# A change to a kernel

A Trainium2 kernel in raw Bass. Each change is traced through the code before it is run; then its result is given, and at the end why.

## The inputs

The reference program's inputs, by name, type and shape:

~~~text
x: float32 [1354, 256]
adj: float32 [1354, 1354]
L0_gnn_Wq: float32 [256, 256]
L0_gnn_bq: float32 [256]
L0_gnn_Wk: float32 [256, 256]
L0_gnn_bk: float32 [256]
L0_gnn_Wv: float32 [256, 256]
L0_gnn_bv: float32 [256]
L1_gnn_W_sa: float32 [256, 256]
L1_gnn_a_sa: float32 [1, 512]
L1_gnn_W_gcnb: float32 [256, 256]
L1_gnn_b_gcnb: float32 [256]
L1_gnn_Wa: float32 [1, 512]
L1_gnn_ba: float32 [1]
L1_gnn_Wb: float32 [1, 512]
L1_gnn_bb: float32 [1]
L2_gnn_W: float32 [256, 256]
L2_gnn_b: float32 [256]
L3_gnn_W: float32 [256, 256]
L3_gnn_U: float32 [256, 256]
~~~

## The kernel

This version passes the check below. Parts that the changes do not touch are left out, as marked.

~~~python
from contextlib import ExitStack
import concourse.bass as bass
from concourse import mybir
ALU = mybir.AluOpType
ACT = mybir.ActivationFunctionType
AX_X = mybir.AxisListType.X
F32 = mybir.dt.float32
F32R = mybir.dt.float32r
BF16 = mybir.dt.bfloat16
P = 128
N = 1354
D = 256
C = D // P
NB = -(-N // P)
LAST = N - (NB - 1) * P
W = D + 2
WA = D + 4
BANK = 512
PER = BANK // P
NG = -(-NB // PER)
# ... lines 21 to 25 left out
RING = 3
LEAD = 8
EPS = 1e-5
TINY = 2.0 ** -60
HALF_SCALE = 0.5 * D ** -0.5
def rows(b):
    return LAST if b == NB - 1 else P
def blocks(g):
    return range(g * PER, min((g + 1) * PER, NB))
def last_of(g):
    return blocks(g)[-1] + 1
class Banks:
    def __init__(self, scores, shifts, moved, values, sums):
        self.scores, self.shifts, self.moved, self.values, self.sums = scores, shifts, moved, values, sums
B0 = Banks([0, 1], [2, 3], [3, 7], [6, 5], [4, 5, 6, 7])
B3 = Banks([4, 5], [6, 7], [6, 7], [1, 2], [0, 1, 2, 3])
TURNED = [[2, 4] * 5 + [2], [3, 7] * 4 + [3, 2, 3], [7, 3] * 4 + [7, 6, 7], [3, 4] * 4 + [3, 0, 3]]
XB_BANKS, XA_BANKS = [4, 5, 6, 7], [0, 1, 2, 3]
# ... lines 44 to 47 left out
def graph_layers_kernel(nc, x, adjT, wq, wk, wvT, wsa, wgcn, w2, w3, w3T, u3T, asa, cols, rws, eye, out):
    with ExitStack() as ctx:
        def sb(name, shape, dt=F32, home=ctx):
            return home.enter_context(nc.sbuf_tensor(name, shape, dt))
# ... lines 52 to 57 left out
        x_sb = sb("x_sb", [P, NB, D])
        adjT_sb = sb("adjT_sb", [P, NB, N])
        big_hi, big_lo = sb("big_hi", [P, NB * W], F32R), sb("big_lo", [P, NB * W], F32R)
        mid_hi, mid_lo = sb("mid_hi", [P, NB * C * P], F32R), sb("mid_lo", [P, NB * C * P], F32R)
        with ExitStack() as early:
            p_hi, p_lo = sb("p_hi", [P, RING, BANK], F32R, early), sb("p_lo", [P, RING, BANK], F32R, early)
        more = sb("more", [P, 2 * RING, BANK])
        with ExitStack() as early:
            v_hi, v_lo = sb("v_hi", [P, NB, W], F32R, early), sb("v_lo", [P, NB, W], F32R, early)
# ... lines 67 to 70 left out
        sb("v_home", [P, 2 * NB * W])
        with ExitStack() as early:
            asa_sb = sb("asa_sb", [P, 2, D], F32, early)
        nz = sb("nz", [P, N + 2], BF16)
        s_sb = sb("s_sb", [P, SLOTS, BANK])
        m_sb = sb("m_sb", [P, 2, BANK])
        wa_hi, wa_lo = sb("wa_hi", [P, C, WA], F32R), sb("wa_lo", [P, C, WA], F32R)
# ... lines 78 to 83 stand in the diff
        z_buf = sb("z_buf", [P, 4, D])
        x_stats = sb("x_stats", [P, NB, 6])
        mr_all = sb("mr_all", [P, NB, 2])
# ... lines 87 to 104 left out
        deg = sb("deg", [P, NB])
        rdeg = sb("rdeg", [P, NB])
        hT = [t[:, 0:C * N].rearrange("p (c n) -> p c n", c=C) for t in (big_hi, big_lo)]
        g = [t[:, :].rearrange("p (b w) -> p b w", w=W) for t in (big_hi, big_lo)]
        tT = [t[:, 0:C * N].rearrange("p (c n) -> p c n", c=C) for t in (mid_hi, mid_lo)]
        hb = [t[:, :].rearrange("p (b c n) -> p b c n", c=C, n=P) for t in (mid_hi, mid_lo)]
# ... lines 111 to 117 stand in the diff
        vb = m_sb[:, :, :].rearrange("p u (h d) -> p (u h) d", d=D)
        bv_row, b2_row, bg_row, bab = rows_sb[:, 0:D], rows_sb[:, D:2 * D], rows_sb[:, 2 * D:3 * D], rows_sb[:, 3 * D:]
        bq_col, bk_col = cols_sb[:, 0, :], cols_sb[:, 1, :]
# ... lines 121 to 138 left out
        ps = ctx.enter_context(nc.psum_tensor("ps", [P, 8, BANK], F32))
# ... lines 140 to 143 left out
        cols_in, ident_in, w_in, wv_in, lw_in, row_in = (sem(n) for n in ("cols_in", "ident_in", "w_in", "wv_in", "lw_in",
                                                                          "row_in"))
        wsa_in, wg_in, w2_in, w3_in, asa_in = (sem(n) for n in ("wsa_in", "wg_in", "w2_in", "w3_in", "asa_in"))
        x_in, a_in = sems("x_in", NG), sems("a_in", 6)
        out_sent, pads_set, consts_set, prep_v = sem("out_sent"), sem("pads_set"), sem("consts_set"), sem("prep_v")
        gq_mm, rcol_mm, bcol_mm, uw_mm, gram_mm = (sem(n) for n in ("gq_mm", "rcol_mm", "bcol_mm", "uw_mm", "gram_mm"))
        rcol_set, bqk_set, uw_set, gram_set, wlr_set, wext_set = (
            sem(n) for n in ("rcol_set", "bqk_set", "uw_set", "gram_set", "wlr_set", "wext_set"))
        whi, wlo = sems("whi", 7), sems("wlo", 7)
        st, mv, veps, rstd, ln = (sem(n) for n in ("st", "mv", "veps", "rstd", "ln"))
        zd, zt, hhi, hlo = (sem(n) for n in ("zd", "zt", "hhi", "hlo"))
        x_add = sems("x_add", 4)
# ... lines 156 to 160 left out
        phi, pf, plo, agg = sem("phi"), sems("pf", 2), sem("plo"), sems("agg", 2)
        bv_add, rinv_set = sem("bv_add"), sems("rinv_set", 2)
        idle_set = sem("idle_set")
        nz_set, nz_sum, rdeg_set = sem("nz_set"), sem("nz_sum"), sem("rdeg_set")
# ... lines 165 to 167 left out
        ahi, alo, alo_odd, xb_mm, xa_mm = sem("ahi"), sem("alo"), sem("alo_odd"), sem("xb_mm"), sem("xa_mm")
        summed, masked, leaky_done, e_hi, e_f, e_lo = (
            sem(n) for n in ("summed", "masked", "leaky_done", "e_hi", "e_f", "e_lo"))
        zz_set, zz_max, t2_set, ez_set, al_set, ral_set, t2_scaled = (
            sem(n) for n in ("zz_set", "zz_max", "t2_set", "ez_set", "al_set", "ral_set", "t2_scaled"))
        rs_set, rsi_set, sal_set, joined, th_set = (sem(n) for n in ("rs_set", "rsi_set", "sal_set", "joined", "th_set"))
        p2_mm, biased, h2hi, h2lo, mask2, agg2 = (sem(n) for n in ("p2_mm", "biased", "h2hi", "h2lo", "mask2", "agg2"))
        eye_add, w_set, tot_add, tot_mm = sem("eye_add"), sem("w_set"), sem("tot_add"), sem("tot_mm")
        def wait(eng, s, value):
            if value > 0:
                eng.wait_ge(s, value)
# ... lines 179 to 184 left out
        def _(sp):
            def weight(dst, src, signal):
                sp.dma_start(dst, src.rearrange("(c p) n -> p c n", p=P)).then_inc(signal, 16)
            def x_part(b0, b1, signal):
                sp.dma_start(x_sb[:, b0:b1, :],
                             x[b0 * P:b1 * P, :].rearrange("(b p) d -> p b d", p=P)).then_inc(signal, 16)
            def adj_part(gi, j0, j1, signal):
                at_ = slice(gi * BANK, gi * BANK + CW[gi])
                sp.dma_start(adjT_sb[:, j0:j1, at_], adjT[:, j0:j1, at_]).then_inc(signal, 16)
            sp.dma_start(cols_sb[:, :, :], cols).then_inc(cols_in, 16)
            x_part(0, 4, x_in[0])
# ... lines 196 to 203 stand in the diff
            sp.wait_ge(pads_set, 1)
            sp.dma_start(x_sb[0:LAST, NB - 1, :], x[(NB - 1) * P:N, :]).then_inc(x_in[2], 16)
            adj_part(0, 0, 3, a_in[0])
            adj_part(0, 3, 6, a_in[1])
            adj_part(0, 6, 9, a_in[2])
            adj_part(0, 9, NB, a_in[3])
            sp.dma_start(rows_sb[:, :], rws.partition_broadcast(P)).then_inc(row_in, 16)
            weight(raw_a[:, :, 0:D], wsa, wsa_in)
# ... lines 212 to 217 stand in the diff
            weight(raw_a[:, :, 0:D], w2, w2_in)
            sp.wait_ge(wlo[3], 1)
            weight(raw_b[:, :, 0:D], w3, w3_in)
            for b in range(NB):
                sp.wait_ge(x_add[3], b + 1)
                sp.dma_start(out[b * P:b * P + rows(b), :], x_sb[0:rows(b), b, :]).then_inc(out_sent, 16)
            sp.wait_ge(out_sent, 16 * NB)
        @block.gpsimd
        def _(pool):
            pool.memset(x_sb[64:P, NB - 1, :], 0.0).then_inc(pads_set, 1)
            pool.wait_ge(pads_set, 1)
            pool.memset(mhalf[:, :], -0.5).then_inc(consts_set, 1)
# ... lines 230 to 244 stand in the diff
                                   ALU.add).then_inc(bv_add, 1)
            for gi in range(NG):
# ... lines 247 to 252 left out
            def sides(gi):
                b0, b1 = blocks(gi)[0], last_of(gi)
                pool.wait_ge(sx_set, b1)
                pool.tensor_scalar(right[:, b0:b1], sx[:, b0:b1, 0], TINY, None, ALU.mult).then_inc(right_set, 1)
                pool.tensor_tensor(ext[:, b0:b1, :], sx[:, b0:b1, 2:4], bab.unsqueeze(1).broadcast_to((P, b1 - b0, 2)),
                                   ALU.add).then_inc(right_set, 1)
            def adj_lo(n):
                pool.wait_ge(ahi, n + 1)
                wait(pool, xb_mm, n - 2)
                pool.tensor_tensor(ring(at[1], n), adj_tile(n), f(ring(at[0], n)), ALU.subtract).then_inc(alo_odd, 1)
            def plus_half(b):
                pool.wait_ge(zd, NB + b + 1)
                pool.tensor_scalar(x_sb[0:rows(b), b, :], x_sb[0:rows(b), b, :], 0.5, None, ALU.add).then_inc(half_add, 1)
# ... lines 266 to 288 left out
            def plus_eye(b):
                r, n = rows(b), (b // PER) * NB + b
                pool.wait_ge(mask2, n + 1)
                pool.tensor_tensor(adjT_sb[0:r, b, b * P:b * P + r], adjT_sb[0:r, b, b * P:b * P + r], ident[0:r, 0:r],
                                   ALU.add).then_inc(eye_add, 1)
# ... lines 294 to 307 left out
            def add_total(n):
                gi, j = n // NB, n % NB
                pool.wait_ge(w_set, n + 1)
                if j:
                    wait(pool, tot_add, 10 * gi + j - 1)
                    r = total[0:rows(j), gi % 2, 0:CW[gi]]
                    pool.tensor_tensor(r, r, slot3(n), ALU.add).then_inc(tot_add, 1)
# ... lines 315 to 317 left out
        def _(act):
            def split(k, dst, src, scale=1.0):
                act.activation(dst, src, ACT.Copy, scale=scale).then_inc(whi[k], 1)
            def z(b, layer):
                act.wait_ge(ln, NG * layer + b // PER + 1)
                wait(act, zt, NB * layer + b - 3)
                act.activation(z_buf[:, b % 4, :], x_sb[:, b, :], ACT.Identity, bias=mr_all[:, b, 0:1],
                               scale=mr_all[:, b, 1:2]).then_inc(zd, 1)
            def h_hi(b, layer):
                act.wait_ge(zt, NB * layer + b + 1)
                if layer == 1 and b == 0:
                    act.wait_ge(s_mm[0], NT)
                if layer == 2 and b == 0:
                    act.wait_ge(xb_mm, NT)
                act.activation(h_block(b, layer)[0], turned(b, layer)[:, :, 0:rows(b)], ACT.Relu).then_inc(hhi, 1)
            def t_hi_part(gi, a):
                for m, bank in enumerate((B3 if a else B0).moved):
                    dst = tT[0][:, m, gi * BANK:gi * BANK + CW[gi]]
                    act.wait_ge(t_mm[a], 2 * gi + m + 1)
                    if a:
                        act.activation(dst, ps[:, bank, 0:CW[gi]], ACT.Copy, scale=TINY).then_inc(t_hi[a], 1)
                    else:
                        act.activation(dst, ps[:, bank, 0:CW[gi]], ACT.Identity, bias=bqk[:, m:m + 1]).then_inc(t_hi[a], 1)
            def values(b, a):
                bank = (B3 if a else B0).values[b % 2]
                act.wait_ge(v_mm[a], b + 1)
                dst = v3[0:rows(b), b, :] if a else v_hi[0:rows(b), b, 0:D]
                act.activation(dst, ps[0:rows(b), bank, 0:D], ACT.Copy).then_inc(vhi[a], 1)
            def exps(n):
                act.wait_ge(s_sub[0], n + 1)
# ... lines 348 to 357 stand in the diff
                act.activation(g[0][0:rows(b), b, :], ps[0:rows(b), bank, 0:W], ACT.Copy).then_inc(ghi, 1)
            def h1_hi(b):
                act.wait_ge(h_mm, b + 1)
                bank = ITEMS.index(("h", b)) % 2
                act.activation(sx[0:rows(b), b, :], ps[0:rows(b), bank, D:WA], ACT.Copy).then_inc(sx_set, 1)
                act.activation(v_hi[0:rows(b), b, 0:D], ps[0:rows(b), bank, 0:D], ACT.Copy).then_inc(h1hi, 1)
            def lay_left(gi):
# ... lines 365 to 390 stand in the diff
            values(1, 0)
            z(6, 0)
            for s in range(NB):
                if 1 <= s and s + 4 < NB:
                    h_hi(s + 4, 0)
# ... lines 396 to 398 left out
                    z(s + 7, 0)
                if s == 6:
# ... lines 401 to 413 stand in the diff
                    act.wait_ge(t_mm[0], 2 * NG)
                    split(2, wa_hi[:, :, :], raw_a[:, :, :])
                if s == 17:
                    act.wait_ge(wext_set, 2)
# ... lines 418 to 422 left out
                if 37 <= s < 41:
                    h_hi(s - 37, 1)
# ... lines 425 to 429 left out
            def adj_hi(n):
                wait(act, xb_mm, n - 2)
                if n < RING:
                    act.wait_ge(h_mm, 2 * n + 2)
                act.activation(ring(at[0], n), adj_tile(n), ACT.Copy).then_inc(ahi, 1)
            def sums(n):
# ... lines 436 to 438 left out
                wait(act, e_lo, n - 5)
                act.activation(sum1(n), left[0:rows(j), gi, 0:CW[gi]], ACT.Identity,
                               bias=right[0:rows(j), j:j + 1]).then_inc(summed, 1)
            def exp1(n):
                act.wait_ge(leaky_done, n + 1)
                wait(act, xa_mm, n - 2)
                act.activation(ring(p_hi, n), sum1(n), ACT.Exp, scale=-1.0 / TINY).then_inc(e_hi, 1)
                act.activation(sum1(n), sum1(n), ACT.Exp, scale=-1.0 / TINY).then_inc(e_f, 1)
            def gates_exp(gi):
                b0, b1 = blocks(gi)[0], last_of(gi)
                act.wait_ge(zz_max, gi + 1)
                act.activation(ez[:, b0:b1, :], zz[:, b0:b1, :], ACT.Exp, scale=-1.0).then_inc(ez_set, 1)
            def scale_b(gi):
                act.wait_ge(ral_set, gi + 1)
                for b in blocks(gi):
                    u, r = t2[0:rows(b), gi % 2, b % PER, :], rows(b)
                    act.wait_ge(t2_set, b + 1)
                    act.activation(u, u, ACT.Copy, scale=ral[0:r, b, 1:2]).then_inc(t2_scaled, 1)
            def tanh(gi):
                for b in blocks(gi):
                    u = t2[0:rows(b), gi % 2, b % PER, :]
                    act.wait_ge(joined, b + 1)
# ... lines 461 to 507 left out
            for k in range(LEAD, NT + LEAD):
# ... lines 509 to 522 left out
                if 27 <= k < 31:
                    z(k - 27, 2)
                if 35 <= k < 39:
# ... lines 526 to 531 stand in the diff
                act.activation(v_hi[0:rows(b), b, 0:D], vb[0:rows(b), b % 4, :], ACT.Copy).then_inc(h2hi, 1)
            tanh(2)
            h_hi(4, 2)
            h_hi(5, 2)
# ... lines 536 to 541 left out
            h_hi(6, 2)
            values2(1)
            h_hi(7, 2)
# ... lines 545 to 557 left out
            act.wait_ge(gram_set, 1)
# ... lines 559 to 585 left out
            def exp3(n):
                gi, j = n // NB, n % NB
                act.wait_ge(s_sub[1], n + 1)
                if j == 0:
                    wait(act, tot_mm, gi - 1)
# ... lines 591 to 595 left out
        def _(dve):
            def split_lo(k, dst, src, hi, scale=None):
# ... lines 598 to 600 left out
                else:
                    dve.scalar_tensor_tensor(out=dst, in0=src, scalar=scale, in1=f(hi), op0=ALU.mult,
                                             op1=ALU.subtract).then_inc(wlo[k], 1)
            def stats(b, layer):
                if layer:
                    dve.wait_ge(x_add[layer - 1], b + 1)
                    dve.wait_ge(zd, NB * (layer - 1) + b + 1)
                dve.bn_stats(x_stats[:, b, :], x_sb[:, b, :]).then_inc(st, 1)
# ... lines 609 to 614 stand in the diff
                dve.scalar_tensor_tensor(out=lo, in0=turned(b, layer)[:, :, 0:rows(b)], scalar=0.0, in1=f(hi), op0=ALU.max,
                                         op1=ALU.subtract).then_inc(hlo, 1)
            def t_lo_part(gi, a):
                for m, bank in enumerate((B3 if a else B0).moved):
                    at_ = slice(gi * BANK, gi * BANK + CW[gi])
                    dve.wait_ge(t_hi[a], 2 * gi + m + 1)
                    if a:
                        dve.scalar_tensor_tensor(out=tT[1][:, m, at_], in0=ps[:, bank, 0:CW[gi]], scalar=TINY,
                                                 in1=f(tT[0][:, m, at_]), op0=ALU.mult, op1=ALU.subtract).then_inc(
                                                     t_lo[a], 1)
                    else:
                        dve.scalar_tensor_tensor(out=tT[1][:, m, at_], in0=ps[:, bank, 0:CW[gi]], scalar=bqk[:, m:m + 1],
                                                 in1=f(tT[0][:, m, at_]), op0=ALU.add, op1=ALU.subtract).then_inc(
                                                     t_lo[a], 1)
            def values_lo(b):
                r, bank = rows(b), B0.values[b % 2]
                dve.wait_ge(vhi[0], b + 1)
                dve.tensor_scalar(r_all[0:r, b:b + 1], ps[0:r, bank, D:D + 1], bqc[0:r, 0:1], None, ALU.add)
                dve.tensor_tensor(v_lo[0:r, b, 0:D], ps[0:r, bank, 0:D], f(v_hi[0:r, b, 0:D]), ALU.subtract).then_inc(vlo, 1)
            def add(n):
                gi, j = n // NB, n % NB
# ... lines 636 to 643 stand in the diff
                                  ALU.add).then_inc(s_add[0], 1)
            def top(gi, a, op):
                k = len(blocks(gi))
                bank = (B3 if a else B0).shifts[gi % 2]
# ... lines 648 to 651 left out
                if a == 0:
                    r = r_all[:, gi * PER:gi * PER + k]
                    dve.wait_ge(mx_red[0], gi + 1)
                    dve.tensor_tensor(mxr[:, gi % 2, 0:k], mxr[:, gi % 2, 0:k], r, ALU.add).then_inc(mx_sum, 1)
                    dve.wait_ge(mx_sum, gi + 1)
                    dve.tensor_tensor(mx[:, gi % 2, 0:k], mxr[:, gi % 2, 0:k], r, ALU.subtract).then_inc(mx_set[0], 1)
            def running(n, a, op):
# ... lines 659 to 662 left out
                m, mine = m_sb[0:rows(j), gi % 2, 0:CW[gi]], slot3 if a else slot
                if j == 1:
                    wait(dve, mt_mm[a], gi - 1)
# ... lines 666 to 669 left out
            def shift(n, a):
                gi, j = n // NB, n % NB
                bank, mine = (B3 if a else B0).shifts[gi % 2], slot3 if a else slot
                dve.wait_ge(mb_mm[a], gi + 1)
                dve.wait_ge(s_max[a], 10 * (gi + 1))
                dve.tensor_tensor(mine(n), mine(n), ps[0:rows(j), bank, 0:CW[gi]], ALU.subtract).then_inc(s_sub[a], 1)
            def weights_lo(n):
# ... lines 677 to 689 stand in the diff
                for b in blocks(gi):
                    r, bank = rows(b), B0.sums[b % PER]
                    dve.reciprocal(rinv[0:r, b:b + 1], ps[0:r, bank, D:D + 1]).then_inc(rinv_set[0], 1)
                for b in blocks(gi):
                    r, bank = rows(b), B0.sums[b % PER]
                    dve.wait_ge(rinv_set[0], b + 1)
                    dve.scalar_tensor_tensor(out=x_sb[0:r, b, :], in0=ps[0:r, bank, 0:D], scalar=rinv[0:r, b:b + 1],
                                             in1=x_sb[0:r, b, :], op0=ALU.mult, op1=ALU.add).then_inc(x_add[0], 1)
            def g_lo(b):
                r, bank = rows(b), ITEMS.index(("g", b)) % 2
                dve.wait_ge(ghi, b + 1)
                dve.tensor_tensor(g[1][0:r, b, :], ps[0:r, bank, 0:W], f(g[0][0:r, b, :]), ALU.subtract).then_inc(glo, 1)
# ... lines 702 to 706 left out
            dve.memset(m_sb[:, :, :], 0.0).then_inc(idle_set, 1)
# ... lines 708 to 722 left out
            def first_stats(gi):
                dve.wait_ge(x_in[gi], 32 if gi == NG - 1 else 16)
                for b in blocks(gi):
                    stats(b, 0)
# ... lines 727 to 733 stand in the diff
            dve.tensor_scalar(raw_b[:, :, D:D + 1], ps[:, 6, 0:C].unsqueeze(2), HALF_SCALE, None,
                              ALU.mult).then_inc(rcol_set, 1)
            h_lo(0, 0)
            dve.wait_ge(bcol_mm, 1)
            dve.tensor_scalar(bqk[:, :], ps[:, 5, 0:C], HALF_SCALE, None, ALU.mult)
            dve.tensor_scalar(bqc[:, :], ps[:, 5, C:C + 1], HALF_SCALE, None, ALU.mult).then_inc(bqk_set, 1)
# ... lines 740 to 745 stand in the diff
            t_lo_part(0, 0)
            h_lo(4, 0)
# ... lines 748 to 750 left out
            def weights1():
# ... lines 752 to 754 left out
                for c in range(C):
                    for s in range(2):
                        wait(dve, wlr_set, 2 * c + s)
                        dve.tensor_tensor_reduce(z_junk, raw_a[:, c, 0:D], asa_sb[:, 1 - s, :], 1.0, 0.0, ALU.mult, ALU.add,
                                                 wlr[:, c, s:s + 1]).then_inc(wlr_set, 1)
                dve.wait_ge(wlr_set, 4)
                dve.tensor_copy(raw_a[:, :, D:D + 2], wlr[:, :, :]).then_inc(wext_set, 1)
            for s in range(NB):
                if 1 <= s and s + 4 < NB:
                    h_lo(s + 4, 0)
                add(s)
# ... lines 766 to 773 stand in the diff
                    t_lo_part(1, 0)
                if s == 9:
                    t_lo_part(2, 0)
            def weights1_b():
                dve.wait_ge(wlo[1], 1)
                dve.tensor_copy(raw_b[:, :, D:D + 1], cols_sb[:, 2, :].unsqueeze(2))
                dve.tensor_copy(raw_b[:, :, D + 1:W], cols_sb[:, 4, :].unsqueeze(2)).then_inc(wext_set, 1)
            for s in range(NB, NT + LAG - 1):
                if s == NB:
                    weights1_b()
# ... lines 784 to 801 stand in the diff
                    split_lo(3, wb_lo[:, :, :], raw_b[:, :, :], wb_hi[:, :, :])
                for b0, first in ((0, 27), (4, 38)):
                    if first <= s < first + 4:
                        stats(b0 + s - first, 1)
                    if first < s <= first + 4:
                        aggr(b0 + s - first - 1, 1)
                if 38 <= s < 42:
                    h_lo(s - 38, 1)
                if 39 <= s < 43:
                    g_lo(s - 39)
                if s == 45:
                    dve.wait_ge(nz_sum, NB)
                    dve.reciprocal(rdeg[:, :], deg[:, :]).then_inc(rdeg_set, 1)
            def adj_lo(n):
                dve.wait_ge(ahi, n + 1)
                wait(dve, xb_mm, n - 2)
                dve.tensor_tensor(ring(at[1], n), adj_tile(n), f(ring(at[0], n)), ALU.subtract).then_inc(alo, 1)
            def mask(n):
                dve.wait_ge(summed, n + 1)
                dve.scalar_tensor_tensor(out=sum1(n), in0=adj_tile(n), scalar=0.0, in1=sum1(n), op0=ALU.is_equal,
                                         op1=ALU.add).then_inc(masked, 1)
# ... lines 823 to 826 left out
            def e_lo_part(n):
                dve.wait_ge(e_f, n + 1)
                wait(dve, xa_mm, n - 2)
                dve.tensor_tensor(ring(p_lo, n), sum1(n), f(ring(p_hi, n)), ALU.subtract).then_inc(e_lo, 1)
            def sums_b(gi):
                dve.wait_ge(xb_mm, NB * (gi + 1))
                dve.wait_ge(right_set, 2 * (gi + 1))
                for b in blocks(gi):
                    r, bank = rows(b), XB_BANKS[b % PER]
                    dve.tensor_tensor(zz[0:r, b, :], ps[0:r, bank, D:W], ext[0:r, b, :], ALU.add).then_inc(zz_set, 1)
                    if gi == 2:
                        dve.wait_ge(x_add[1], b % PER + 1)
                    dve.tensor_tensor(t2[0:r, gi % 2, b % PER, :], ps[0:r, bank, 0:D], bg_row[0:r, :],
                                      ALU.add).then_inc(t2_set, 1)
                b0, b1 = blocks(gi)[0], last_of(gi)
                dve.wait_ge(zz_set, b1)
                dve.tensor_scalar(zz[:, b0:b1, :], zz[:, b0:b1, :], -87.0, None, ALU.max).then_inc(zz_max, 1)
            def gates(gi):
                b0, b1 = blocks(gi)[0], last_of(gi)
                dve.wait_ge(ez_set, gi + 1)
                dve.tensor_scalar(ez[:, b0:b1, :], ez[:, b0:b1, :], 1.0, None, ALU.add).then_inc(al_set, 1)
                dve.wait_ge(al_set, gi + 1)
                dve.reciprocal(ral[:, b0:b1, :], ez[:, b0:b1, :]).then_inc(ral_set, 1)
            def join(gi):
                b0, b1 = blocks(gi)[0], last_of(gi)
                dve.wait_ge(xa_mm, NB * (gi + 1))
                for b in blocks(gi):
                    r, bank = rows(b), XA_BANKS[b % PER]
                    dve.tensor_scalar(rs1[0:r, b:b + 1], ps[0:r, bank, D:D + 1], EPS, None, ALU.add).then_inc(rs_set, 1)
                dve.wait_ge(rs_set, b1)
                dve.reciprocal(rsi[:, b0:b1], rs1[:, b0:b1]).then_inc(rsi_set, 1)
                dve.wait_ge(rsi_set, gi + 1)
                dve.wait_ge(ral_set, gi + 1)
                dve.tensor_tensor(sal[:, b0:b1], ral[:, b0:b1, 0], rsi[:, b0:b1], ALU.mult).then_inc(sal_set, 1)
# ... lines 861 to 1053 left out
        def _(pe):
            def turn(b, layer):
                pe.wait_ge(zd, NB * layer + b + 1)
                wait(pe, hlo, NB * layer + turned_before(b, layer) if turned_before(b, layer) else 0)
                for c in range(C):
                    ins = pe.transpose(turned(b, layer)[:, c, :], z_buf[:, b % 4, c * P:(c + 1) * P], ident[:, :])
                ins.then_inc(zt, 1)
            def weight_product(bank, lhsT, rhs):
                for m in range(C):
                    for c in range(C):
                        ins = pe.matmul(ps[:, bank, m * D:(m + 1) * D], lhsT[:, c, m * P:(m + 1) * P], rhs[:, c, :],
                                        start=(c == 0), stop=(c == C - 1))
                return ins
# ... lines 1067 to 1078 left out
            def values(b, a):
# ... lines 1080 to 1082 left out
                if a:
                    wait(pe, vhi[1], b - 1)
                else:
                    wait(pe, vlo, b - 1)
                n = D if a else W
                project(ps[0:rows(b), bank, 0:n], b, layer, (wb_hi, wb_lo), n).then_inc(v_mm[a], 1)
            def make_t(gi, a):
                layer = 3 if a else 0
                pe.wait_ge(hlo, NB * layer + last_of(gi))
                for m, bank in enumerate((B3 if a else B0).moved):
                    wait(pe, t_lo[a], 2 * (gi - 1) + m + 1)
# ... lines 1094 to 1099 left out
            def score(n, a):
                gi, j = n // NB, n % NB
                banks, layer = (B3, 3) if a else (B0, 0)
                pe.wait_ge(t_lo[a], 2 * gi + 2)
                pe.wait_ge(hlo, NB * layer + (max(j + 1, 8) if a else j + 1))
                wait(pe, s_add[a], n - 1)
# ... lines 1106 to 1111 left out
            def turn_max(gi, a):
# ... lines 1113 to 1118 left out
                for b in blocks(gi):
                    k = b % PER
                    ins = pe.transpose(ps[:, bank, k * P:(k + 1) * P], m_sb[:, gi % 2, k * P:(k + 1) * P], ident[:, :])
                ins.then_inc(mt_mm[a], 1)
            def spread_max(gi, a):
                bank = (B3 if a else B0).shifts[gi % 2]
                pe.wait_ge(mx_set[a], gi + 1)
                for b in blocks(gi):
                    k = b % PER
# ... lines 1128 to 1137 stand in the diff
                    pe.matmul(out_ap, left_[0][0:k, n % RING, mine], right_[1][0:k, j, 0:cols_], start=False, stop=False)
                before_lo()
                for b in blocks(gi):
                    mine = slice((b % PER) * P, (b % PER) * P + rows(b))
                    ins = pe.matmul(ps[0:rows(b), banks[b % PER], 0:cols_], left_[1][0:k, n % RING, mine],
                                    right_[0][0:k, j, 0:cols_], start=False, stop=(j == NB - 1))
                return ins
            def aggregate0(n):
                gi = n // NB
                pe.wait_ge(phi, n + 1)
                if n == 0:
# ... lines 1149 to 1185 stand in the diff
                score(s, 0)
                if s + 2 < NB:
                    values(s + 2, 0)
# ... lines 1189 to 1206 left out
            def project_g(b):
# ... lines 1208 to 1210 left out
                project(ps[0:rows(b), bank, 0:W], b, 1, (wb_hi, wb_lo), W).then_inc(g_mm, 1)
# ... lines 1212 to 1216 left out
            def lay_left(gi):
                bank = item("left", gi)
                pe.wait_ge(sx_set, last_of(gi))
# ... lines 1220 to 1223 left out
            for s in range(NB, NT + LAG):
# ... lines 1225 to 1233 left out
                if s == 36:
                    pe.wait_ge(s_sub[0], 2 * NB)
                    pe.wait_ge(x_add[0], 2 * PER)
                    turn(0, 1)
                    turn(1, 1)
                if 38 <= s < 42:
                    project_g(s - 38)
                if s in (39, 40):
                    turn(s - 37, 1)
                if s == 46:
                    turn(4, 1)
                if s == 47:
                    turn(5, 1)
            def aggregate_b(n):
                gi = n // NB
                pe.wait_ge(ahi, n + 1)
                pe.wait_ge(glo, n % NB + 1)
# ... lines 1251 to 1260 stand in the diff
                pe.wait_ge(h1lo, n % NB + 1)
                if n == 0:
# ... lines 1263 to 1271 stand in the diff
            turn(7, 1)
            project_g(6)
# ... lines 1274 to 1282 left out
            turn(8, 1)
# ... lines 1284 to 1299 left out
            for k in range(LEAD, NT + LEAD):
# ... lines 1301 to 1303 left out
                if k == 35:
                    pe.wait_ge(t2_set, 8)
                    pe.wait_ge(joined, 8)
                    turn(0, 2)
                    turn(1, 2)
                if k == 37:
                    turn(2, 2)
                if k == 38:
# ... lines 1312 to 1322 stand in the diff
            def aggregate2(n):
                gi, j = n // NB, n % NB
                pe.wait_ge(mask2, n + 1)
                pe.wait_ge(h2lo, j + 1)
                if n == 0:
                    pe.wait_ge(joined, NB)
# ... lines 1329 to 1332 left out
                if n == 2 * NB:
                    pe.wait_ge(x_add[2], PER)
# ... lines 1335 to 1358 left out
            for n in range(6, NT):
                aggregate2(n)
                if 2 * NB + 1 <= n < 2 * NB + 5:
                    pe.wait_ge(x_add[2], PER if n == 2 * NB + 1 else 2 * PER)
                    turn(n - 2 * NB - 1, 3)
                if n == 2 * NB + 8:
                    pe.wait_ge(wlo[6], 1)
                    pe.wait_ge(x_add[2], 2 * PER)
# ... lines 1367 to 1369 left out
            def aggregate3(n):
# ... lines 1371 to 1376 left out
                if n % NB == 0:
                    wait(pe, x_add[3], last_of(gi - 1) if gi else 0)
# ... lines 1379 to 1451 left out
~~~

## The check

Each version is built for the chip and then run in the instruction-level simulator with its race detector on. The run must end, and the outputs must be finite and agree with the reference within bounds. A version can fail by a data race, a semaphore race, a deadlock, NaN or inf, wrong values, a read of memory that it has not written, or a refusal by the build. The simulator fills memory that was never written with NaN and refuses most reads of bytes that still belong to an earlier tile.

## Change 1, to the kernel above

~~~diff
--- before.py
+++ after.py
@@ -78,6 +78,7 @@
         wb_hi, wb_lo = sb("wb_hi", [P, C, W], F32R), sb("wb_lo", [P, C, W], F32R)
         raw_a, raw_b = sb("raw_a", [P, C, WA]), sb("raw_b", [P, C, W])
         gram = sb("gram", [P, C, D])
+        w3T_sb, u3T_sb = sb("w3T_sb", [P, C, D]), sb("u3T_sb", [P, C, D])
         rows_sb = sb("rows_sb", [P, 3 * D + 2])
         cols_sb = sb("cols_sb", [P, 6, C])
         ident = sb("ident", [P, P])
@@ -111,7 +112,7 @@
         at = [t[:, 0:RING * BANK].rearrange("p (r n) -> p r n", r=RING) for t in (mid_hi, mid_lo)]
         def staged(k):
             return s_sb[:, k, :].rearrange("p (c n) -> p c n", c=C)
-        w3T_sb, u3T_sb, uw, wq_sb, wk_sb = (staged(k) for k in (8, 9, 10, 11, 12))
+        wq_sb, wk_sb = staged(11), staged(12)
         bq_rep = s_sb[:, 14, 0:C * P].rearrange("p (c n) -> p c n", c=C)
         left = s_sb[:, 0:3, :]
         t2 = s_sb[:, 3:7, :].rearrange("p (u h) (b d) -> p u (h b) d", u=2, d=D)
@@ -196,8 +197,6 @@
             weight(wq_sb, wq, w_in)
             weight(wk_sb, wk, w_in)
             sp.dma_start(ident[:, :], eye).then_inc(ident_in, 16)
-            weight(w3T_sb, w3T, lw_in)
-            weight(u3T_sb, u3T, lw_in)
             x_part(4, 8, x_in[1])
             weight(raw_b[:, :, 0:D], wvT, wv_in)
             x_part(8, NB - 1, x_in[2])
@@ -212,6 +211,8 @@
             sp.dma_start(asa_sb[:, :, :], asa.partition_broadcast(P)).then_inc(asa_in, 16)
             adj_part(1, 0, NB, a_in[4])
             adj_part(2, 0, NB, a_in[5])
+            weight(w3T_sb[:, :, :], w3T, lw_in)
+            weight(u3T_sb[:, :, :], u3T, lw_in)
             sp.wait_ge(wlo[1], 1)
             weight(raw_b[:, :, 0:D], wgcn, wg_in)
             sp.wait_ge(wlo[2], 1)
@@ -230,15 +231,12 @@
             pool.wait_ge(consts_set, 1)
             def norm(layer, gi):
                 b0, b1 = blocks(gi)[0], last_of(gi)
-                pool.wait_ge(mv, NB * layer + b1)
-                pool.tensor_scalar(mr_all[:, b0:b1, 1], mr_all[:, b0:b1, 1], EPS, None, ALU.add)
-                pool.tensor_scalar(mr_all[:, b0:b1, 0], mr_all[:, b0:b1, 0], -1.0, None, ALU.mult).then_inc(veps, 1)
                 pool.wait_ge(veps, NG * layer + gi + 1)
                 pool.tensor_tensor(mr_all[:, b0:b1, 1], mr_all[:, b0:b1, 1], mhalf[:, 0:1].broadcast_to((P, b1 - b0)),
                                    ALU.pow).then_inc(rstd, 1)
                 pool.wait_ge(rstd, NG * layer + gi + 1)
-                pool.tensor_tensor(mr_all[:, b0:b1, 0], mr_all[:, b0:b1, 0], mr_all[:, b0:b1, 1],
-                                   ALU.mult).then_inc(ln, 1)
+                pool.scalar_tensor_tensor(out=mr_all[:, b0:b1, 0], in0=mr_all[:, b0:b1, 0], scalar=-1.0,
+                                          in1=mr_all[:, b0:b1, 1], op0=ALU.mult, op1=ALU.mult).then_inc(ln, 1)
             def add_bv(b):
                 pool.wait_ge(zd, b + 1)
                 pool.tensor_tensor(x_sb[0:rows(b), b, :], x_sb[0:rows(b), b, :], bv_row[0:rows(b), :],
@@ -348,10 +346,17 @@
                 wait(act, agg[0], n - 2)
                 act.activation(ring(p_hi, n), slot(n), ACT.Exp, scale=2.0).then_inc(phi, 1)
                 act.activation(slot(n), slot(n), ACT.Exp, scale=2.0).then_inc(pf[0], 1)
+            def nonzero(k):
+                wait(act, nz_sum, k)
+                if k == 0:
+                    act.wait_ge(wext_set, 1)
+                    for part in a_in:
+                        act.wait_ge(part, 16)
+                act.activation(nz[0:rows(k), 0:N], adjT_sb[0:rows(k), k, :], ACT.Sign).then_inc(nz_set, 1)
             def degree(k):
                 u = nz[0:rows(k), 0:N]
                 act.wait_ge(nz_set, k + 1)
-                act.activation(u, u, ACT.Copy, accum_out=deg[0:rows(k), k:k + 1]).then_inc(nz_sum, 1)
+                act.activation(u, u, ACT.Square, accum_out=deg[0:rows(k), k:k + 1]).then_inc(nz_sum, 1)
             def g_hi(b):
                 act.wait_ge(g_mm, b + 1)
                 bank = ITEMS.index(("g", b)) % 2
@@ -365,26 +370,17 @@
                 act.wait_ge(left_mm, gi + 1)
                 bank = ITEMS.index(("left", gi)) % 2
                 act.activation(left[:, gi, 0:CW[gi]], ps[:, bank, 0:CW[gi]], ACT.Copy, scale=TINY).then_inc(left_set, 1)
-            z(0, 0)
-            z(1, 0)
             act.wait_ge(gq_mm, 1)
             split(0, wa_hi[:, :, 0:D], ps[:, 3, :].rearrange("p (c n) -> p c n", c=C), HALF_SCALE)
-            z(2, 0)
-            h_hi(0, 0)
-            z(3, 0)
-            h_hi(1, 0)
-            h_hi(2, 0)
-            h_hi(3, 0)
-            act.wait_ge(uw_mm, 1)
-            act.activation(uw, ps[:, 1, :].rearrange("p (c n) -> p c n", c=C), ACT.Copy).then_inc(uw_set, 1)
+            for b in range(4):
+                h_hi(b, 0)
+            act.wait_ge(zd, 4)
             z(4, 0)
             act.wait_ge(wv_in, 16)
             act.wait_ge(rcol_set, 1)
             split(1, wb_hi[:, :, :], raw_b[:, :, :])
             act.wait_ge(bqk_set, 1)
             t_hi_part(0, 0)
-            act.wait_ge(gram_mm, 1)
-            act.activation(gram[:, :, :], ps[:, 0, :].rearrange("p (c n) -> p c n", c=C), ACT.Copy).then_inc(gram_set, 1)
             h_hi(4, 0)
             z(5, 0)
             values(0, 0)
@@ -401,13 +397,14 @@
                     t_hi_part(1, 0)
                 if s == 9:
                     t_hi_part(2, 0)
-                if 6 <= s:
-                    degree(s - 6)
             for s in range(NB, NT + 13):
                 if s >= 13:
                     exps(s - 13)
-                if 6 <= s < NB + 6:
-                    degree(s - 6)
+                if 13 <= s < 13 + 2 * NB:
+                    if (s - 13) % 2:
+                        degree((s - 13) // 2)
+                    else:
+                        nonzero((s - 13) // 2)
                 if s == 14:
                     act.wait_ge(wext_set, 1)
                     act.wait_ge(wsa_in, 16)
@@ -526,6 +523,14 @@
                     h_hi(k - 35, 2)
                 if k >= 39:
                     z(4 + k - 39, 2)
+                if k == 36:
+                    act.wait_ge(uw_mm, 1)
+                    act.activation(gram[:, :, :], ps[:, 4, :].rearrange("p (c n) -> p c n", c=C),
+                                   ACT.Copy).then_inc(uw_set, 1)
+                if k == 39:
+                    act.wait_ge(gram_mm, 1)
+                    act.activation(gram[:, :, :], ps[:, 5, :].rearrange("p (c n) -> p c n", c=C),
+                                   ACT.Copy).then_inc(gram_set, 1)
             def values2(b):
                 act.wait_ge(biased, b + 1)
                 act.wait_ge(xa_mm, NT)
@@ -609,6 +614,10 @@
             def aggr(b, layer):
                 dve.wait_ge(st, NB * layer + b + 1)
                 dve.bn_aggr(mr_all[:, b, :], x_stats[:, b, :]).then_inc(mv, 1)
+                if b + 1 == last_of(b // PER):
+                    g0 = b // PER * PER
+                    dve.wait_ge(mv, NB * layer + b + 1)
+                    dve.tensor_scalar(mr_all[:, g0:b + 1, 1], mr_all[:, g0:b + 1, 1], EPS, None, ALU.add).then_inc(veps, 1)
             def h_lo(b, layer):
                 hi, lo = h_block(b, layer)
                 dve.wait_ge(hhi, NB * layer + b + 1)
@@ -636,8 +645,6 @@
                 dve.wait_ge(a_in[(0 if j < 3 else 1 if j < 6 else 2 if j < 9 else 3) if gi == 0 else 3 + gi], 16)
                 dve.wait_ge(s_mm[0], n + 1)
                 wait(dve, plo, n - SLOTS + 1)
-                if n == 8:
-                    dve.wait_ge(gram_mm, 1)
                 if n == 11:
                     dve.wait_ge(bcol_mm, 1)
                 dve.tensor_tensor(slot(n), ps[0:rows(j), B0.scores[n % 2], 0:CW[gi]], adj_tile(n),
@@ -677,13 +684,6 @@
                 dve.wait_ge(pf[0], n + 1)
                 wait(dve, agg[0], n - 2)
                 dve.tensor_tensor(ring(p_lo, n), slot(n), f(ring(p_hi, n)), ALU.subtract).then_inc(plo, 1)
-            def nonzero(k):
-                wait(dve, nz_sum, k)
-                if k == 0:
-                    dve.wait_ge(wext_set, 1)
-                    for part in a_in:
-                        dve.wait_ge(part, 16)
-                dve.tensor_scalar(nz[0:rows(k), 0:N], adjT_sb[0:rows(k), k, :], 0.0, None, ALU.not_equal).then_inc(nz_set, 1)
             def add_out(gi):
                 dve.wait_ge(agg[0], NB * (gi + 1))
                 dve.wait_ge(bv_add, NB)
@@ -727,7 +727,10 @@
                 for b in blocks(gi):
                     aggr(b, 0)
             first_stats(0)
-            first_stats(1)
+            dve.wait_ge(ln, 1)
+            for b in range(4):
+                dve.tensor_scalar(z_buf[:, b, :], x_sb[:, b, :], mr_all[:, b, 1:2], mr_all[:, b, 0:1], ALU.mult,
+                                  ALU.add).then_inc(zd, 1)
             dve.wait_ge(gq_mm, 1)
             split_lo(0, wa_lo[:, :, 0:D], ps[:, 3, :].rearrange("p (c n) -> p c n", c=C), wa_hi[:, :, 0:D], HALF_SCALE)
             dve.wait_ge(rcol_mm, 1)
@@ -740,6 +743,7 @@
             h_lo(1, 0)
             h_lo(2, 0)
             h_lo(3, 0)
+            first_stats(1)
             first_stats(2)
             split_lo(1, wb_lo[:, :, :], raw_b[:, :, :], wb_hi[:, :, :])
             dve.wait_ge(bqk_set, 1)
@@ -766,8 +770,6 @@
                 running(s, 0, ALU.max)
                 if s == 4:
                     weights1()
-                if s >= 5:
-                    nonzero(s - 5)
                 if s + 2 < NB:
                     values_lo(s + 2)
                 if s == 6:
@@ -784,18 +786,17 @@
                 for gi in range(NG):
                     if s == NB * gi + 12:
                         top(gi, 0, ALU.max)
-                    if gi < 2 and s == NB * gi + 26:
-                        add_out(gi)
                 if s < NT:
                     add(s)
                 if 13 <= s < NT + 13:
                     shift(s - 13, 0)
+                for gi in range(2):
+                    if s == NB * gi + 25:
+                        add_out(gi)
                 if s < NT:
                     running(s, 0, ALU.max)
                 if s >= 14:
                     weights_lo(s - 14)
-                if s < 16:
-                    nonzero(s - 5)
                 if s == 16:
                     split_lo(2, wa_lo[:, :, :], raw_a[:, :, :], wa_hi[:, :, :])
                 if s == 19:
@@ -1128,10 +1129,12 @@
                     ins = pe.transpose(ps[:, bank, k * P:(k + 1) * P], mx[:, gi % 2, k:k + 1].broadcast_to((P, P)),
                                        ident[:, :])
                 ins.then_inc(mb_mm[a], 1)
-            def weighted(n, banks, left_, right_, cols_, before_lo):
+            def weighted(n, banks, left_, right_, cols_, before_lo, emptied):
                 gi, j = n // NB, n % NB
                 k = rows(j)
                 for b in blocks(gi):
+                    if j == 0 and b >= PER:
+                        pe.wait_ge(emptied, b - PER + 1)
                     mine = slice((b % PER) * P, (b % PER) * P + rows(b))
                     out_ap = ps[0:rows(b), banks[b % PER], 0:cols_]
                     pe.matmul(out_ap, left_[0][0:k, n % RING, mine], right_[0][0:k, j, 0:cols_], start=(j == 0), stop=False)
@@ -1149,37 +1152,31 @@
                     pe.wait_ge(hlo, NB)
                     pe.wait_ge(vlo, NB)
                     pe.wait_ge(t_lo[0], 2 * NG)
-                if n % NB == 0:
-                    wait(pe, x_add[0], last_of(gi - 1) if gi else 0)
-                weighted(n, B0.sums, (p_hi, p_lo), (v_hi, v_lo), W, lambda: pe.wait_ge(plo, n + 1)).then_inc(agg[0], 1)
+                weighted(n, B0.sums, (p_hi, p_lo), (v_hi, v_lo), W, lambda: pe.wait_ge(plo, n + 1),
+                         x_add[0]).then_inc(agg[0], 1)
             pe.wait_ge(idle_set, 1)
+            for k in range(8):
+                pe.matmul(ps[:, 0, 0:D], m_sb[:, 0, 0:P], m_sb[:, 1, 0:D], start=True, stop=True)
             pe.wait_ge(w_in, 32)
             weight_product(3, wq_sb, wk_sb).then_inc(gq_mm, 1)
             pe.wait_ge(cols_in, 16)
             weight_column(6, wq_sb, bk_col).then_inc(rcol_mm, 1)
             pe.wait_ge(ident_in, 16)
-            turn(0, 0)
-            turn(1, 0)
+            for b in range(4):
+                turn(b, 0)
             pe.wait_ge(prep_v, 1)
             weight_column(5, wk_sb, bq_col)
             for c in range(C):
                 ins = pe.matmul(ps[:, 5, C:C + 1], bq_rep[:, c, :], bk_col[:, c:c + 1],
                                 start=(c == 0), stop=(c == C - 1))
             ins.then_inc(bcol_mm, 1)
-            turn(2, 0)
-            turn(3, 0)
-            pe.wait_ge(lw_in, 32)
-            weight_product(1, u3T_sb, w3T_sb).then_inc(uw_mm, 1)
             pe.wait_ge(wlo[0], 1)
-            pe.wait_ge(bqk_set, 1)
             make_t(0, 0)
-            pe.wait_ge(uw_set, 1)
-            weight_product(0, w3T_sb, uw).then_inc(gram_mm, 1)
             turn(4, 0)
             pe.wait_ge(wlo[1], 1)
+            pe.wait_ge(bqk_set, 1)
             values(0, 0)
             values(1, 0)
-            pe.wait_ge(gram_set, 1)
             for s in range(NB):
                 if 1 <= s and s + 4 < NB:
                     turn(s + 4, 0)
@@ -1251,10 +1248,8 @@
                 if n == 0:
                     pe.wait_ge(x_add[0], NB)
                     pe.wait_ge(hlo, NB + 8)
-                if n % NB == 0:
-                    wait(pe, t2_set, last_of(gi - 1) if gi else 0)
-                weighted(n, XB_BANKS, at, g, W,
-                         lambda: pe.wait_ge(alo_odd if n % 2 else alo, n // 2 + 1)).then_inc(xb_mm, 1)
+                weighted(n, XB_BANKS, at, g, W, lambda: pe.wait_ge(alo_odd if n % 2 else alo, n // 2 + 1),
+                         t2_set).then_inc(xb_mm, 1)
             def aggregate_a(n):
                 gi = n // NB
                 pe.wait_ge(e_hi, n + 1)
@@ -1263,9 +1258,8 @@
                     pe.wait_ge(left_set, NG)
                     pe.wait_ge(h1lo, NB)
                     pe.wait_ge(hlo, 2 * NB)
-                if n % NB == 0:
-                    wait(pe, joined, last_of(gi - 1) if gi else 0)
-                weighted(n, XA_BANKS, (p_hi, p_lo), (v_hi, v_lo), W, lambda: pe.wait_ge(e_lo, n + 1)).then_inc(xa_mm, 1)
+                weighted(n, XA_BANKS, (p_hi, p_lo), (v_hi, v_lo), W, lambda: pe.wait_ge(e_lo, n + 1),
+                         joined).then_inc(xa_mm, 1)
             project_g(4)
             turn(6, 1)
             project_g(5)
@@ -1312,11 +1306,19 @@
                     turn(3, 2)
                 if k == 40:
                     turn(4, 2)
+                if k == 35:
+                    pe.wait_ge(lw_in, 32)
+                    pe.wait_ge(t2_set, NB)
+                    weight_product(4, u3T_sb, w3T_sb).then_inc(uw_mm, 1)
+                if k == 38:
+                    pe.wait_ge(uw_set, 1)
+                    weight_product(5, w3T_sb, gram).then_inc(gram_mm, 1)
             def project2(b):
                 pe.wait_ge(hlo, 2 * NB + b + 1)
                 pe.wait_ge(wlo[4], 1)
                 if b < 2:
                     pe.wait_ge(t2_set, NB)
+                    pe.wait_ge(gram_set, 1)
                 else:
                     pe.wait_ge(biased, b - 1)
                 project(ps[0:rows(b), P2_BANKS[b % 2], 0:D], b, 2, (wa_hi, wa_lo), D).then_inc(p2_mm, 1)
~~~

### Trace

1. The hunks, in order.
 - `w3T_sb`, `u3T_sb` become SBUF tensors of their own; `uw` disappears.
 - Their loads (`lw_in`) move after `a_in[5]`.
 - Pool `norm` loses its `mv` wait and three ops, and gains a `scalar_tensor_tensor`. DVE `aggr` gains EPS and `veps`.
 - ACT gets `nonzero` (Sign, `nz_set`); `degree` uses Square.
 - ACT loses `z(0..3,0)`. DVE writes `z_buf[0..3]` and `zd`. ACT waits `zd` 4.
 - The uw and gram products move to k = 35 to 39, banks 4 and 5, through `gram`.
 - DVE drops `nonzero` and the `gram_mm` wait, and moves `first_stats(1)` and `add_out`.
 - `weighted` waits `emptied` per block.
 - PE gets 8 dummy matmuls into bank 0. `turn(0..3,0)` now all stand before `prep_v` and the bcol products, and the `bqk_set` wait moves below `make_t(0,0)`.

2. Space. The addition is 2 * 2 * 256 * 4 = 4,096 bytes per partition. Old printed tensors: x 11,264, adjT 59,576, big 22,704, mid 22,528, more 12,288, v_home 22,704, nz 2,712, m 4,096, wa 4,160, wb 4,128, raw 4,144, gram 2,048, rows 3,080, cols 48, ident 512, z_buf 4,096, stats, mr and degrees 440. That is 180,528, plus `s_sb`. Slot 14 is used, so `SLOTS` is at least 15: 30,720 more, 211,248 before and 215,344 after. The Trainium skill on SBUF gives 224 KiB (229,376 bytes) active and about 208 KiB (212,992) usable after the DMA-descriptor scratch. `SLOTS` and lines 87 to 104 are left out, and whether this build reserves the scratch is not printed; this kernel's printed DMAs are all issued from `sp`. The total fits the active size and exceeds the reduced one by 2,352 bytes. This stays open as a risk of refusal.

3. Norm. `aggr(3,0)` waits `mv` 4, adds EPS to `mr_all[:,0:4,1]` and raises `veps` to 1. Pool waits `veps >= 1`, takes the power, raises `rstd`, then computes (mean * -1) * rstd, the same value as before. For layer 1, `stats` waits `zd` of the former layer, so that layer's readers of the block are finished. Each group has one `veps` increment, at b = 3, 7 and 10. The values and the order hold.

4. Does `zd` have two unordered writers? DVE increments 1 to 4, after `dve.wait_ge(ln, 1)`. ACT runs `act.wait_ge(zd, 4)` before `z(4,0)`, whose increment makes 5. The order is closed by that wait. The operands `mr_all[:, b, 1:2]` and `mr_all[:, b, 0:1]` are fp32 [P,1] scalars, which VectorE takes.

5. Start of the kernel, PE side. `idle_set` comes from DVE's memset, so the dummy matmuls read written `m_sb`. Then come the gq product (bank 3), the rcol product (bank 6), `ident_in`, and `for b in range(4): turn(b, 0)`. Only after that loop come `pe.wait_ge(prep_v, 1)`, the bank 5 products and `ins.then_inc(bcol_mm, 1)`.

6. What does each `turn` wait for? `wait(pe, hlo, NB * layer + turned_before(b, layer) ...)`. `TURNED[0] = [2, 4] * 5 + [2]`, so b = 0, 1, 2, 3 take banks 2, 4, 2, 4. The body of `turned_before` is left out. Its use and the bank list fit one reading: the count of `hlo` reached when the bank's former block has been read by `h_lo`. That gives 0, 0, 1, 2. A smaller count for b = 3 would let PE write bank 4 while DVE may read block 1 there, which the Trainium skill on PSUM calls a collision even at disjoint columns of one bank and quadrant.

7. DVE side, by its printed lines: `first_stats(0)`, `ln` 1, four z writes, `gq_mm`, `split_lo(0)`, `rcol_mm`, the `rcol_set` write, `h_lo(0, 0)`, then `dve.wait_ge(bcol_mm, 1)`, the `bqk` and `bqc` writes, and only then `h_lo(1, 0)`, `h_lo(2, 0)`, `h_lo(3, 0)`. The line numbers leave no room for another `h_lo(1, 0)`: 734 to 739 end with `bqk_set`, and 740 to 745 begin with `h_lo(1, 0)`.

8. Running it by hand. `turn(0)` needs `zd` 1 and `turn(1)` needs `zd` 2; both run, `zt` = 2. ACT, after `gq_mm` and split 0, does `h_hi(0)` and `h_hi(1)`, so `hhi` = 2, and stops at `h_hi(2)` for `zt` 3. DVE does `h_lo(0)`: `hlo` = 1. `turn(2)` passes with `hlo` 1, so `zt` = 3, and ACT does `h_hi(2)`. `turn(3)` needs `hlo` 2. DVE stands at `bcol_mm >= 1` with `hlo` = 1.

9. Can anything else free it? The only printed increment of `bcol_mm` is PE's, behind `turn(3,0)` in the PE stream. The second `hlo` increment is DVE's `h_lo(1,0)`, behind the `bcol_mm` wait. Neither ACT nor Pool increments either in the printed lines. In the old order the bank 5 products stood after `turn(1,0)` and before `turn(2,0)`, so `bcol_mm` came with `hlo` still 0 and DVE went on. The move closes a cycle: PE waits for DVE's `hlo` 2, DVE waits for PE's `bcol_mm` 1.

10. Remaining places. `weighted` waits `emptied` at j == 0 for b - PER + 1 before that bank's first matmul: for b = 4 it asks 1, for b = 10 it asks 7, the bank's former block each time. In `nonzero`, Sign of adjT followed by Square gives 1 for every nonzero entry, the same degree as not_equal. In the gram path, ACT writes `gram` with uw, PE reads it into bank 5, and `gram_mm` orders the second write of `gram`; `project2` waits `gram_set`. For the bank 4 product, `t2_set` NB covers DVE's last read of that bank in `sums_b`. Whether `pool.scalar_tensor_tensor` is accepted on GpSimd the Trainium skill does not say.

11. Weighing. The cycle between `turn(3,0)` and `bcol_mm` is met at the start and on every schedule, given the bank reuse read in step 6. A space refusal would come earlier, but rests on a limit and tensors not printed. The forecast is that PE and DVE wait on each other for ever.

Verdict before the run: it deadlocks (chance of passing: 5 in 100).

### Result

The version was refused by the build.

~~~text
ValueError: I-111: Engine Pool is invalid for TensorScalarPtr instruction. Must be DVE. A scalar_tensor_tensor runs only on the Vector engine (DVE), and the compiler refuses the program. Use nc.vector.scalar_tensor_tensor
  line 1451, in kernel: graph_layers_kernel(nc, *args)
  line 226, in graph_layers_kernel: @block.gpsimd
  line 245, in _: norm(0, gi)
  line 238, in norm: pool.scalar_tensor_tensor(out=mr_all[:, b0:b1, 0], in0=mr_all[:, b0:b1, 0], scalar=-1.0,
~~~

## Trying a fix

The message says that `scalar_tensor_tensor` runs only on DVE and is invalid for engine Pool. Its lines 245 and 238 are the call `norm(0, gi)` and the `pool.scalar_tensor_tensor` that the change put in place of a `tensor_scalar` by -1.0 and a `tensor_tensor`. No other printed Pool line uses that instruction. The repair must form (mean * -1) * rstd with instructions Pool takes: negate column 0 after the `veps` wait, raise `rstd` there, multiply after the `rstd` wait. EPS and `veps` stay on DVE. Behind the refusal stands the cycle of steps 8 and 9: `turn(3, 0)` likely needs `hlo` 2, while DVE waits for `bcol_mm` before `h_lo(1, 0)`. Moving that call above the wait opens it and keeps the four turns together.

~~~diff
--- before.py
+++ after.py
@@ -234,8 +234,9 @@
                 pool.wait_ge(veps, NG * layer + gi + 1)
                 pool.tensor_tensor(mr_all[:, b0:b1, 1], mr_all[:, b0:b1, 1], mhalf[:, 0:1].broadcast_to((P, b1 - b0)),
-                                   ALU.pow).then_inc(rstd, 1)
+                                   ALU.pow)
+                pool.tensor_scalar(mr_all[:, b0:b1, 0], mr_all[:, b0:b1, 0], -1.0, None, ALU.mult).then_inc(rstd, 1)
                 pool.wait_ge(rstd, NG * layer + gi + 1)
-                pool.scalar_tensor_tensor(out=mr_all[:, b0:b1, 0], in0=mr_all[:, b0:b1, 0], scalar=-1.0,
-                                          in1=mr_all[:, b0:b1, 1], op0=ALU.mult, op1=ALU.mult).then_inc(ln, 1)
+                pool.tensor_tensor(mr_all[:, b0:b1, 0], mr_all[:, b0:b1, 0], mr_all[:, b0:b1, 1],
+                                   ALU.mult).then_inc(ln, 1)
             def add_bv(b):
                 pool.wait_ge(zd, b + 1)
@@ -738,8 +739,8 @@
                               ALU.mult).then_inc(rcol_set, 1)
             h_lo(0, 0)
+            h_lo(1, 0)
             dve.wait_ge(bcol_mm, 1)
             dve.tensor_scalar(bqk[:, :], ps[:, 5, 0:C], HALF_SCALE, None, ALU.mult)
             dve.tensor_scalar(bqc[:, :], ps[:, 5, C:C + 1], HALF_SCALE, None, ALU.mult).then_inc(bqk_set, 1)
-            h_lo(1, 0)
             h_lo(2, 0)
             h_lo(3, 0)
~~~

Pool again uses only operations it used before, with one increment per semaphore and group. The `rstd` increment stands on the second of two Pool operations, as `veps` did in the passing kernel. `h_lo(1, 0)` needs only `hhi` 2, which `turn(1, 0)` and ACT supply, so `hlo` 2 frees `turn(3, 0)` and `bcol_mm` follows. The build passed the SBUF declarations, which eases the space risk. Left-out lines around the moved gram products and `add_out` remain the main doubt. Chance of passing: 66 in 100.

The patched version passed the check.

The patched version passed, so the Pool forms build, and the semaphores, values and space hold in the check; it was not run on a chip. The patch cures the refusal. It gives up the fused Pool instruction, and `bqk` and `bqc` now wait for `h_lo(1, 0)`. No run tested that hunk alone, so the cycle stays unproven: its `hlo` 2 is a guess at the left-out `turned_before`, as "likely" marks.

## Why change 1 failed

The build's rule decides, and the message states it: `scalar_tensor_tensor` belongs to the Vector engine, so issuing it from the Pool block is refused whatever the shapes, values or semaphores. Before the change, `norm` was protected because it formed the product on Pool from a `tensor_scalar` and a `tensor_tensor`, both forms that the build accepts there.

On a chip. The build refuses this version, so no program exists and nothing reaches a chip.

The trace in hindsight. Step 10 met the deciding call and left open whether GpSimd accepts it. Step 3 had already taken it as computing "the same value as before", checking arithmetic and not the engine. The printed code gave a warning: every other printed `scalar_tensor_tensor` is issued by `dve`, and apart from `memset` Pool's printed compute instructions are `tensor_tensor` and `tensor_scalar`. That does not state the rule, but it marked the call as this engine's first printed use of the form. Step 11 does not list this legality question among the risks, and its forecast of a wait for ever, with the verdict, names an end that this version never reaches.

The cycle of steps 5 to 9 is a second fault if step 6 reads `turned_before` rightly, since its body is not printed. No run showed it: the failing version stopped at the build, and the patched version already has `h_lo(1, 0)` above the `bcol_mm` wait. Its pass agrees with that reading without proving it. Even so, a build refusal comes before any hang.

Step 2 left space open as a risk; the patched version, whose patch leaves the allocations alone, shows that it fits.

To carry over. When a change moves or fuses arithmetic onto another engine, check that the builder accepts that instruction form there: `scalar_tensor_tensor` is refused on Pool and accepted on DVE. An engine's first use of a form in the kernel deserves this check before any ordering is traced.
